# A change to a kernel

A Trainium2 kernel in raw Bass. Each change is traced through the code before it is run; then its result is given, and at the end why.

## The kernel

This version passes the check below. Parts that the changes do not touch are left out, as marked.

~~~python
from contextlib import ExitStack
from itertools import islice
import concourse.bass as bass
import numpy as np
from concourse import mybir
F32 = mybir.dt.float32
F32R = mybir.dt.float32r
BF16 = mybir.dt.bfloat16
I32 = mybir.dt.int32
U32 = mybir.dt.uint32
ALU = mybir.AluOpType
ACT = mybir.ActivationFunctionType
AX = mybir.AxisListType.X
P = 128
B = 4
T = 512
NT = T // P
D = 256
DC = D // P
HEADS = 16
HD = D // HEADS
EPS = 1e-5
INTER = 1024
FC = INTER // P
EXPERTS = 512
EC = EXPERTS // P
# ... lines 27 to 33 left out
        self.eng, self.sem, self.per = eng, sem, per
# ... lines 35 to 52 left out
class Scope:
    def __init__(self, nc, name, stack, pool=None):
        self.nc, self.name, self.stack, self.pool = nc, name, stack, pool
    def sb(self, name, shape, dt=F32):
        return self.stack.enter_context(self.nc.sbuf_tensor(f"{self.name}_{name}", shape, dt))
    def sem(self, name):
        if self.pool is None:
            return self.stack.enter_context(self.nc.semaphore(f"{self.name}_{name}"))
        self.pool.append(self.nc.alloc_semaphore(name=f"{self.name}_{name}"))
        return self.pool[-1]
# ... lines 63 to 67 left out
    def __init__(self, s, tiles=NT):
        self.tiles = tiles
# ... lines 70 to 90 left out
def norm_apply(dve, x, b, nb, xn, first=0):
    for t in range(NT):
        last = dve.tensor_scalar(xn[:, t, :], x[:, 4 * b + t, :], nb.mv[:, first + t, 0:1], nb.y[:, first + t:first + t + 1],
                                 ALU.subtract, ALU.mult)
# ... lines 95 to 100 left out
class Halves:
    def __init__(self, high, low):
        self.high, self.low = high, low
# ... lines 104 to 123 left out
def expert_feed_forward(nc, name, g, w, sources=None, load_later=()):
    w_gate, w_up, w_down, w_de, w_ue, wq, kb = (w[n] for n in ("gate", "up", "down", "de", "ue", "wq", "kb"))
    x, ps, ident = g["x"], g["ps"], g["ident"]
    ROWS = [0, 2, 1, 3]
    ROW_BANK = [4, 6, 6, 4]
    NCH = FC + EC
    U = NT
    K8 = TOPK
    RING, LAG = 4, 3
    CHUNKS = B * NCH
    with ExitStack() as stack:
# ... lines 135 to 139 left out
        H = INTER // 2
        left, right, first, second, both = slice(0, H), slice(H, INTER), slice(0, FC // 2), slice(FC // 2, FC), slice(None)
# ... lines 142 to 192 left out
        w_high, w_low = s.sem("w_high"), s.sem("w_low")
        block = stack.enter_context(nc.Block())
        @block.sync
        def _(sp):
            for k, (key, halves, at) in enumerate(parts):
                if k == N_WTS:
                    sp.wait_ge(transposed, 2)
                sp.dma_start(raw[k][:], sources[key][at]).then_inc(part_in[k], 16)
            for dst, src, sem in load_later:
                sp.dma_start(dst, src).then_inc(sem, 16)
        @block.tensor
        def _(pe):
            def weights(key, after=False):
                found = [k for k, part in enumerate(parts) if part[0] == key]
                if found:
                    pe.wait_ge(w_low, found[-1 if after else 0] + 1)
            def rows(k):
# ... lines 210 to 214 left out
                transpose_row(pe, ps, ROW_BANK[k], xn[:, k % 2, :, :], ident).then_inc(transposed, 1)
# ... lines 216 to 261 left out
            def down(b, j):
# ... lines 263 to 270 left out
                pe.wait_ge(low_done, NCH * b + j + 1)
# ... lines 272 to 297 left out
        def _(act):
            def cut(k):
                if k < len(parts):
                    key, halves, at = parts[k]
                    act.wait_ge(part_in[k], 16)
                    act.activation(halves.high[at], raw[k][:], ACT.Copy).then_inc(w_high, 1)
            def high_row(k):
                act.wait_ge(transposed, k + 1)
                act.activation(xT.high[:, :, ROWS[k], :], ps[:, ROW_BANK[k]:ROW_BANK[k] + DC, :], ACT.Copy).then_inc(xh_ready, 1)
            def copy_queries(k):
                act.wait_ge(q_ready, k + 1)
                act.activation(qT[k][:, :], ps[:, ROW_BANK[k], :], ACT.Copy).then_inc(qt_ready, 1)
            def copy_scores(k):
                act.wait_ge(r_ready, k + 1)
                act.activation(scores[:, NT * ROWS[k]:NT * ROWS[k] + NT, :],
                               ps[:, ROW_BANK[k] + 1, :].rearrange("p (t k) -> p t k", t=NT), ACT.Copy).then_inc(r_free, 1)
            def high_part(n):
                act.wait_ge(prod_done, n + 1)
                at_least(act, down_done, n - RING + 1)
                act.activation(hc.high[:, n % RING, :], h[:, n % RING, :], ACT.Copy).then_inc(high_done, 1)
# ... lines 318 to 348 left out
        def _(pool):
# ... lines 350 to 356 left out
            for k, (key, halves, at) in enumerate(parts):
                pool.wait_ge(w_high, k + 1)
                pool.tensor_tensor(halves.low[at], raw[k][:], halves.high[at], ALU.subtract).then_inc(w_low, 1)
            for b in range(B):
                for j in range(NCH):
                    n = NCH * b + j
                    pool.wait_ge(high_done, n + 1)
                    pool.tensor_tensor(hc.low[:, j % RING, :], h[:, j % RING, :], hc.high[:, j % RING, :],
                                       ALU.subtract).then_inc(low_done, 1)
# ... lines 366 to 371 left out
        def _(dve):
            c = Chain(dve, route_steps, 54)
            def take(k):
                dve.wait_ge(xh_ready, k + 1)
                dve.tensor_tensor(xT.low[:, :, ROWS[k], :], ps[:, ROW_BANK[k]:ROW_BANK[k] + DC, :], xT.high[:, :, ROWS[k], :],
                                  ALU.subtract).then_inc(xl_ready, 1)
# ... lines 378 to 473 left out
            def add_to_x(b):
                dve.wait_ge(down_done, NCH * (b + 1))
# ... lines 476 to 490 left out
            if parts:
                dve.wait_ge(w_low, N_H)
            for b in range(B):
                if b > 0:
                    c.resume(b)
                for j in range(NCH):
                    product(b, j)
                    if parts and b == 0 and j == FC - 2:
                        dve.wait_ge(w_low, N_WTS)
# ... lines 500 to 511 left out
UNIT = 4
DATA = 48
class Jobs:
    def __init__(self):
        self.number, self.bank, self.freed_by, self.count, self.before = {}, {}, {}, {}, {}
# ... lines 517 to 520 left out
        self.turns[engine] = self.turns.get(engine, 0) + 1
        self.freed_by[job], self.count[job] = engine, self.turns[engine]
        self.before[job] = self.in_bank.get(bank)
        self.in_bank[bank] = job
# ... lines 525 to 534 stand in the diff
    LAG, PVLAG = 7, 1
    RING = PVLAG + 2
    SC, CTX, MISC = 4, 6, 7
    CHUNKS = ["q0", "k0", "q1", "k1"] if causal else ["q0", "k0", "q1"]
    NCH = len(CHUNKS)
    rows_of = {ch: P if causal or ch[0] == "q" else KH * HD for ch in CHUNKS}
    n_v = KH * HD
    VJ = 2 if causal else 1
    jobs = Jobs()
    early, at = [], [([], []) for _ in range(STEPS + LAG + PVLAG + 7)]
    def projections(b):
        for k, ch in enumerate(CHUNKS):
            parts = ["plain"] if causal else ["plain", "swapped"]
            for m, part in enumerate(parts):
                yield k, m, ("project", b, ch, part)
    for c in range(DC):
        early.append(("rows", 0, c))
# ... lines 552 to 583 left out
    def emptied_by(job):
# ... lines 585 to 587 left out
        return "dve" if kind == "values" and causal else "act"
    for k, job in enumerate([j for j in early if j[0] != "high"]):
        jobs.add(job, (MISC, 6, 5, 4, 3, 2)[k % 6], emptied_by(job))
    n_early = len(jobs.number)
    for both in at:
        for half in both:
            for job in half:
                if job[0] not in ("high", "context"):
                    jobs.add(job, MISC, emptied_by(job))
    with ExitStack() as stack:
        s = Scope(nc, name, stack, g["to_clear"])
        nb0, nb = NormBuffers(Scope(nc, name + "_first", stack), NT), NormBuffers(s, (B - 1) * NT)
        minus = s.sb("minus", [P, (B - 1) * NT])
        xn = s.sb("xn", [P, NT, D])
        xT = Halves(s.sb("xh", [P, DC, T], F32R), s.sb("xl", [P, DC, T], F32R))
# ... lines 603 to 619 stand in the diff
        ctxT = s.sb("ctxT", [P, DC, T])
        norm0_steps, norm_steps, den_steps = s.sem("norm0_steps"), s.sem("norm_steps"), s.sem("den_steps")
        stats_ready, xn_ready, w_high, w_low = s.sem("stats_ready"), s.sem("xn_ready"), s.sem("w_high"), s.sem("w_low")
        filled, const_ready, const_loaded = s.sem("filled"), s.sem("const_ready"), s.sem("const_loaded")
        ready, free = s.sem("ready"), {"dve": s.sem("free_dve"), "act": s.sem("free_act")}
        xh_ready, high_ready, low_ready = s.sem("xh_ready"), s.sem("high_ready"), s.sem("low_ready")
        rotated, turned = s.sem("rotated"), s.sem("turned")
        stack_loaded, m_loaded = [s.sem("stack_loaded0"), s.sem("stack_loaded1")], s.sem("m_loaded")
        r1_ready, r1_free = s.sem("r1_ready"), s.sem("r1_free")
        s_ready, exp_done, pv_done = s.sem("s_ready"), s.sem("exp_done"), s.sem("pv_done")
# ... lines 630 to 635 stand in the diff
                at_least(eng, stack_loaded[half], loads[half] * b)
        def wait_weights(eng, sem, n):
            if causal:
                eng.wait_ge(sem, n)
            else:
                eng.wait_ge(g["arrived"]["att1"], g["loads"]["att1"])
        FIRST, REST = 16 * (len(load_first) - (1 if causal else 0)), 16 * len(load_rest)
        def width1(qt):
# ... lines 644 to 689 stand in the diff
                sp.dma_start(dst, src).then_inc(rest_in, 16)
# ... lines 691 to 705 stand in the diff
            later = iter(load_later)
            for b in range(B):
# ... lines 708 to 721 stand in the diff
                prev = jobs.before[job]
                if prev is not None:
                    pe.wait_ge(free[jobs.freed_by[prev]], jobs.count[prev])
                return ps[:, jobs.bank[job], :]
            def rows(b, c):
                bank = take_bank(("rows", b, c))
                pe.wait_ge(xn_ready, b + 1)
                for t in range(NT):
                    last = pe.transpose(bank[:, t * P:(t + 1) * P], xn[:, t, c * P:(c + 1) * P], ident[:, :])
                last.then_inc(ready, 1)
            def wait_rows(b):
                job = ("rows", b, DC - 1)
                pe.wait_ge(free["dve"], jobs.count[job])
            def project(b, ch, kind):
                wt = cut["w" + ch[0] + ("2" if kind == "swapped" else "")]
                pe.wait_ge(w_low, names.index("w" + ch[0] + ("2" if kind == "swapped" else "")) + 1)
# ... lines 738 to 746 left out
            def values(b, v):
                pe.wait_ge(w_low, len(names))
# ... lines 749 to 751 left out
                for m in range(per):
                    t = per * v + m
                    for c in range(DC):
                        for k, (xp, wp) in enumerate(products(xT, cut["wv"])):
# ... lines 756 to 758 left out
            def scores1(n):
                u, qt = n // 2 // NT, n // 2 % NT
                b = u // 4
# ... lines 762 to 799 stand in the diff
                pe.wait_ge(exp_done, UNIT * (s3 + 1))
                if kt == 0:
                    at_least(pe, ctx_out, u)
                    job = ("values", b, VJ - 1)
                    pe.wait_ge(free[jobs.freed_by[job]], jobs.count[job])
                for j in range(UNIT):
                    hd = UNIT * (u % 4) + j
                    last = pe.matmul(ps[SLOT * j:SLOT * (j + 1), CTX, T - width2(kt):T], va[:, b % 2, kt, hd % KH, :],
                                     pr[:, s3 % RING, j, 0:width2(kt)], start=kt == 0, stop=kt == NT - 1,
                                     skip_group_check=True)
                last.then_inc(pv_done, 1)
            def maxima(u):
                bank = take_bank(("maxima", u))
                pe.wait_ge(r1_free, 2 * NT * (u + 1))
                pe.transpose(bank[0:16, 0:P], negm[:, u % 2, :], ident[:, :]).then_inc(ready, 1)
# ... lines 815 to 835 left out
            def do(job):
                kind, *a = job
                if kind == "rows":
                    rows(*a)
                elif kind == "project":
                    project(*a)
                elif kind == "values":
                    values(*a)
                elif kind == "maxima":
                    maxima(*a)
                elif kind == "flip":
                    flip(*a)
                elif kind == "merge":
                    merge(*a)
                elif kind == "out":
                    out(*a)
            wait_weights(pe, first_in, FIRST)
            for job in early:
                do(job)
# ... lines 855 to 861 stand in the diff
                if s1 < STEPS and s1 % (PER_B // 2) == 0:
                    half = s1 % PER_B // (PER_B // 2)
                    pe.wait_ge(stack_loaded[half], loads[half] * (s1 // PER_B + 1))
                if 0 <= s2 < STEPS and s2 % NT == 0:
                    pe.wait_ge(m_loaded, 32 * (s2 // NT + 1))
                for half in range(2):
# ... lines 868 to 871 left out
                    if causal and s1 < STEPS:
                        masks1(2 * s1 + half)
                    if causal and 0 <= s2 < STEPS:
# ... lines 875 to 883 left out
        def _(act):
            def rows(b, c):
                act.wait_ge(ready, jobs.number[("rows", b, c)])
# ... lines 887 to 889 left out
                act.activation(xT.high[:, c, :], ps[:, jobs.bank[("rows", b, c)], :], ACT.Copy).then_inc(xh_ready, 1)
            def project(b, ch, kind):
                job, k, n = ("project", b, ch, kind), CHUNKS.index(ch), rows_of[ch]
                if causal:
                    stacked(act, b)
                    act.wait_ge(ready, jobs.number[job])
                    act.activation(part.high[0:n, k, :], ps[0:n, jobs.bank[job], :], ACT.Identity,
                                   bias=w["bqk"][0:n, k:k + 1]).then_inc(high_ready, 1)
                elif kind == "swapped":
                    at_least(act, turned, NCH * b + k - 1)
                    act.wait_ge(ready, jobs.number[job])
                    act.activation(rot[0:n, k % 2, :], ps[0:n, jobs.bank[job], :], ACT.Copy).then_inc(free["act"], 1)
            def high(b, ch):
                k, n = CHUNKS.index(ch), rows_of[ch]
                stacked(act, b)
                act.wait_ge(turned, NCH * b + k + 1)
                act.activation(part.high[0:n, k, :], qk[0:n, k, :], ACT.Copy).then_inc(high_ready, 1)
            def values(b, v):
                if not causal:
                    job = ("values", b, v)
                    if b >= 2:
                        act.wait_ge(pv_done, PER_B * (b - 1))
                    act.wait_ge(ready, jobs.number[job])
                    act.activation(va[:, b % 2, :, :, 0:HD],
                                   ps[:, jobs.bank[job], 0:NT * n_v].rearrange("p (t h d) -> p t h d", t=NT, h=KH),
                                   ACT.Copy).then_inc(free["act"], 1)
            def maxima(u):
                at_least(act, m_loaded, 32 * (u - 1))
                act.wait_ge(ready, jobs.number[("maxima", u)])
                act.activation(mT[:, u % 2, :], ps[0:16, MISC, 0:P], ACT.Copy).then_inc(free["act"], 1)
            def context(u):
# ... lines 921 to 923 left out
                act.activation(ctxs[:, :], ps[:, CTX, :], ACT.Copy).then_inc(ctx_out, 1)
            def merge(b, c):
# ... lines 926 to 928 left out
                act.activation(ctxT[:, c, :], ps[:, MISC, :], ACT.Copy).then_inc(free["act"], 1)
            def do(job):
                kind, *a = job
                if kind == "rows":
                    rows(*a)
                elif kind == "project":
                    project(*a)
                elif kind == "high":
                    high(*a)
                elif kind == "values":
                    values(*a)
                elif kind == "maxima":
                    maxima(*a)
                elif kind == "context":
                    context(*a)
                elif kind == "merge":
# ... lines 945 to 951 stand in the diff
                act.activation(cut[n].high[:], w[n][:], ACT.Copy).then_inc(w_high, 1)
            for job in early:
                do(job)
            for t, (middle, end) in enumerate(at):
                s2 = t - LAG
                for half, todo in enumerate((middle, end)):
                    if 0 <= s2 < STEPS:
                        at_least(act, pv_done, s2 - RING + 1)
                        n = width2(s2 % NT)
                        for k in range(2):
                            j = 2 * half + k
                            act.wait_ge(s_ready, UNIT * s2 + j + 1)
                            act.activation(pr[:, s2 % RING, j, 0:n], ps[:, SC + k, 0:n], ACT.Exp,
                                           scale=HD ** -0.5).then_inc(exp_done, 1)
                    for job in todo:
                        do(job)
        @block.gpsimd
        def _(pool):
# ... lines 970 to 975 stand in the diff
                sin = w["sin" + ch[0]]
                pool.wait_ge(free["act"], jobs.count[("project", b, ch, "swapped")])
                pool.tensor_tensor(rot[0:n, k % 2, :], rot[0:n, k % 2, :], sin[0:n, :], ALU.mult).then_inc(rotated, 1)
                if b == 0:
                    return
                pool.wait_ge(free["dve"], jobs.count[("project", b, ch, "plain")])
                pool.wait_ge(rotated, NCH * b + k + 1)
                pool.tensor_tensor(qk[0:n, k, :], qk[0:n, k, :], rot[0:n, k % 2, :], ALU.add).then_inc(turned, 1)
            def low(b, ch):
                k, n = CHUNKS.index(ch), rows_of[ch]
                stacked(pool, b)
                pool.wait_ge(high_ready, NCH * b + k + 1)
                pool.tensor_tensor(part.low[0:n, k, :], qk[0:n, k, :], part.high[0:n, k, :], ALU.subtract).then_inc(low_ready, 1)
            def normalise(b):
                pool.wait_ge(stats_ready, 1)
                pool.wait_ge(ready, jobs.number[("rows", b - 1, DC - 1)])
# ... lines 992 to 1004 left out
            if causal:
                add_bias(0)
                add_bias(1)
            for t, both in enumerate(at):
                for half in both:
                    for job in half:
                        if not causal and job[0] == "project" and job[3] == "swapped":
                            turn(job[1], job[2])
                        if job[0] == "high":
                            low(job[1], job[2])
                if t % PER_B == 6 and 2 <= t // PER_B + 2 < B:
                    normalise(t // PER_B + 2)
                    if causal:
                        add_bias(t // PER_B + 2)
# ... lines 1019 to 1026 stand in the diff
            def rows(b, c):
                job = ("rows", b, c)
                dve.wait_ge(xh_ready, DC * b + c + 1)
                dve.tensor_tensor(xT.low[:, c, :], ps[:, jobs.bank[job], :], xT.high[:, c, :], ALU.subtract).then_inc(free["dve"], 1)
            def project(b, ch, kind):
                job, k, n = ("project", b, ch, kind), CHUNKS.index(ch), rows_of[ch]
                if causal:
                    dve.wait_ge(high_ready, NCH * b + k + 1)
                    dve.scalar_tensor_tensor(part.low[0:n, k, :], ps[0:n, jobs.bank[job], :], w["bqk"][0:n, k:k + 1],
                                             part.high[0:n, k, :], ALU.add, ALU.subtract).then_inc(free["dve"], 1)
                elif kind == "plain":
                    if b > 0:
                        dve.wait_ge(low_ready, NCH * (b - 1) + k + 1)
                    dve.wait_ge(ready, jobs.number[job])
                    dve.tensor_tensor(qk[0:n, k, :], ps[0:n, jobs.bank[job], :], w["cos" + ch[0]][0:n, :],
                                      ALU.mult).then_inc(free["dve"], 1)
            def values(b, v):
                if causal:
                    job = ("values", b, v)
                    if b >= 2:
                        dve.wait_ge(pv_done, PER_B * (b - 1))
# ... lines 1048 to 1052 left out
            def turned0(ch):
                k, n = CHUNKS.index(ch), rows_of[ch]
                dve.wait_ge(free["dve"], jobs.count[("project", 0, ch, "plain")])
                dve.wait_ge(rotated, k + 1)
                dve.tensor_tensor(qk[0:n, k, :], qk[0:n, k, :], rot[0:n, k % 2, :], ALU.add).then_inc(turned, 1)
            def low0(ch):
                k, n = CHUNKS.index(ch), rows_of[ch]
                dve.wait_ge(high_ready, k + 1)
                dve.tensor_tensor(part.low[0:n, k, :], qk[0:n, k, :], part.high[0:n, k, :], ALU.subtract).then_inc(low_ready, 1)
            def flip(u):
# ... lines 1063 to 1068 left out
                grp = u % 4
# ... lines 1070 to 1078 left out
            def do(job):
# ... lines 1080 to 1090 left out
                elif kind == "high" and a[0] == 0:
                    turned0(a[1])
                    low0(a[1])
            def row_max(n):
                u, qt, half = n // 2 // NT, n // 2 % NT, n % 2
                if u >= 2 and n % (2 * NT) == 0:
                    dve.wait_ge(ready, jobs.number[("maxima", u - 2)])
                dve.wait_ge(r1_ready, 2 * n + 2)
                m = negm[:, u % 2, :].rearrange("p (e c) -> p e c", e=2)[:, :, NT * half + qt]
                dve.tensor_reduce(m, ps[:, 2 * half:2 * half + 2, 0:width1(qt)], AX, ALU.max, negate=True).then_inc(r1_free, 1)
            if causal:
                dve.wait_ge(x0_in, 16)
            c0 = Chain(dve, norm0_steps, NormBuffers.steps(NT))
            c0.start(0)
            norm_stats(dve, c0, g, 0, nb0)
            c0.end()
# ... lines 1107 to 1113 stand in the diff
            c = Chain(dve, norm_steps, NormBuffers.steps((B - 1) * NT))
            c.start(0)
            norm_stats(dve, c, g, 1, nb)
            c.end()
            dve.tensor_scalar(minus[:, :], nb.mv[:, :, 0], -1.0, None, ALU.mult).then_inc(stats_ready, 1)
            for t, (middle, end) in enumerate(at):
                for half, todo in enumerate((middle, end)):
# ... lines 1121 to 1124 left out
def feature_attention(nc, name, g):
    x, ps, ident = g["x"], g["ps"], g["ident"]
    with ExitStack() as stack:
# ... lines 1128 to 1132 left out
        pr = s.sb("probs", [P, DC, D])
# ... lines 1134 to 1141 left out
        def _(pe):
# ... lines 1143 to 1167 left out
            transpose_row(pe, ps, 1, xn, ident).then_inc(tr_ready, 1)
            with pe.Fori(1, B) as b:
                energy(b)
                result(b - 1)
                transpose_row(pe, ps, 1, xn, ident).then_inc(tr_ready, 1)
            result(B - 1)
        @block.scalar
        def _(act):
            def exp_and_copy(b):
# ... lines 1177 to 1181 left out
                act.activation(xT[:, :, :], ps[:, 1:3, :], ACT.Copy).then_inc(xt_ready, 1)
            def copy_attention(b):
                act.wait_ge(at_ready, b + 1)
                act.activation(attT[:, :, :], ps[:, 3, :].rearrange("p (j i) -> p j i", j=DC), ACT.Copy).then_inc(attt_ready, 1)
# ... lines 1186 to 1233 left out
def feed_forward_and_scan(nc, name, g, raw, w_down, scan, out):
    x, ps, ident = g["x"], g["ps"], g["ident"]
    w_act, w_rec, w_val = scan["act"], scan["rec"], scan["val"]
    PASSES = 2 * B
    CHUNKS = FC * PASSES
# ... lines 1239 to 1288 left out
    with ExitStack() as stack:
# ... lines 1290 to 1314 left out
        w_high, w_low, consts = s.sem("w_high"), s.sem("w_low"), s.sem("consts")
# ... lines 1316 to 1323 left out
        peak_steps, divided, scan_steps, filled = s.sem("peak_steps"), s.sem("divided"), s.sem("scan_steps"), s.sem("filled")
        out_steps = s.sem("out_steps")
        block = stack.enter_context(nc.Block())
        H = INTER // 2
        both, left, right = slice(None), slice(0, H), slice(H, INTER)
        parts = [("gate", (both, both, left)), ("up", (both, both, left)), ("gate", (both, both, right)), ("up", (both, both, right))]
        @block.sync
        def _(sp):
            for b in range(B):
                sp.wait_ge(x_done, B + b + 1)
                sp.dma_start(out[:, NT * b:NT * (b + 1), :], x[:, NT * b:NT * (b + 1), :]).then_inc(stored, 16)
            sp.wait_ge(stored, 16 * B)
        @block.tensor
        def _(pe):
# ... lines 1338 to 1342 left out
            def row(kind, k, c):
# ... lines 1344 to 1348 left out
            def act_gate(b, part):
                bank = take_bank(("act", b, part))
                if part == 0:
                    pe.wait_ge(free["act"], jobs.count[("row", "s", b, DC - 1)])
# ... lines 1353 to 1365 left out
            def value(b, m):
                bank = take_bank(("out", b, m))
                pe.wait_ge(filled, b + 1)
# ... lines 1369 to 1384 left out
            def chunk(n):
                p, j = n // FC, n % FC
                bank = 2 * (n % 2)
                if j == 0:
                    pe.wait_ge(free["dve"], jobs.count[("row", "f", p, DC - 1)])
                if n in (0, FC // 2):
                    pe.wait_ge(w_low, 2 if n == 0 else 4)
# ... lines 1392 to 1424 left out
        def _(act):
            cs, cr = Chain(act, act_steps, 1), Chain(act, r_steps, 2)
            def row(kind, k, c):
                job = ("row", kind, k, c)
                act.wait_ge(ready, jobs.number[job])
                if kind == "f":
                    act.activation(xT.high[:, k % 2, c, :], ps[:, jobs.bank[job], :], ACT.Copy).then_inc(xh_ready, 1)
                else:
                    act.activation(xs[:, c, 1:T + 1], ps[:, jobs.bank[job], :], ACT.Copy).then_inc(free["act"], 1)
# ... lines 1434 to 1439 left out
            def square(b):
# ... lines 1441 to 1443 left out
                act.activation(sq[:, :, :], z[:, :, :], ACT.Square, bias=halfone[:, 1:2]).then_inc(sq_ready, 1)
# ... lines 1445 to 1477 left out
            for n, at in parts:
                act.activation(halves[n].high[at], raw[n][at], ACT.Copy).then_inc(w_high, 1)
# ... lines 1480 to 1492 left out
        def _(pool):
# ... lines 1494 to 1508 left out
            for k, (n, at) in enumerate(parts):
                pool.wait_ge(w_high, k + 1)
                pool.tensor_tensor(halves[n].low[at], raw[n][at], halves[n].high[at], ALU.subtract).then_inc(w_low, 1)
# ... lines 1512 to 1515 left out
        def _(dve):
            c = Chain(dve, sel_steps, 11)
            cp, cx, co = Chain(dve, peak_steps, 2), Chain(dve, scan_steps, 4 * (S1 - 1 + len(TREE) + 1)), Chain(dve, out_steps, 2)
            def row(kind, k, c):
                job = ("row", kind, k, c)
                dve.wait_ge(xh_ready, DC * k + c + 1)
                dve.tensor_tensor(xT.low[:, k % 2, c, :], ps[:, jobs.bank[job], :], xT.high[:, k % 2, c, :],
                                  ALU.subtract).then_inc(free["dve"], 1)
# ... lines 1524 to 1574 left out
            def fill(b):
# ... lines 1576 to 1579 left out
                dve.sem_inc(filled, 1)
# ... lines 1581 to 1654 left out
            for n in range(SLOTS):
# ... lines 1656 to 1663 left out
                if n == FC:
                    dve.wait_ge(w_low, len(parts))
# ... lines 1666 to 1668 left out
def stages(nc, a, out):
    with ExitStack() as stack:
        def place(names, into):
            return {n: into.enter_context(nc.sbuf_tensor("sb_" + n, list(a[n].shape), a[n].dtype)) for n in names}
# ... lines 1673 to 1679 stand in the diff
        scan = ["s_act", "s_rec", "s_val"]
        sb, loads = {}, {}
        sb.update(place([*common, "f0_kb"], stack))
        def place_halves(names, into):
            return {n: Halves(*(into.enter_context(nc.sbuf_tensor(f"{n}_{part}", list(a[n].shape), F32R))
                                for part in ("high", "low"))) for n in names}
# ... lines 1686 to 1692 left out
            loads[key] = 16 * len(names)
            return [(sb[n][:], a[n], arrived[key]) for n in names]
        g = dict(x=x, to_clear=[], ps=ps, arrived=arrived, loads=loads, ident=sb["ident"], identb=sb["identb"],
# ... lines 1696 to 1702 stand in the diff
                      [*[(sb[n][:], a[n]) for n in rest_names], (x[:, NT:, :], a["x"][:, NT:, :])],
                      loading(["iota", "rankw", "f0_kb"], "router"))
        high_end = stack.enter_context(ExitStack())
        for n in att1:
            sb[n] = high_end.enter_context(nc.sbuf_tensor("sb_" + n, list(a[n].shape), a[n].dtype, side="right"))
# ... lines 1708 to 1715 left out
        sb.update(place([*scan, "f1_down"], stack))
        with nc.Block() as block:
            @block.sync
            def _(sp):
                for dst, src, sem in loading(scan, "scan"):
                    sp.dma_start(dst, src).then_inc(sem, 16)
        with ExitStack() as staged:
            sb.update(place(ffn1, staged))
# ... lines 1724 to 1727 left out
        high_end.close()
        feed_forward_and_scan(nc, "tail", g, w_of("f1_", ffn1), sb["f1_down"], w_of("s_", scan), out)
def bf16_bits(v):
# ... lines 1731 to 1743 stand in the diff
    turn = {}
    for which, heads in (("q", HEADS // 2), ("k", 4)):
        d = head_rows(heads) % HD
        sign = np.where(d % 2 == 0, -1.0, 1.0)
# ... lines 1748 to 1756 stand in the diff
    }
def rows(w):
    return np.ascontiguousarray(w.reshape(w.shape[0] // P, P, w.shape[1]).transpose(1, 0, 2))
def swapped(w):
    return w.reshape(w.shape[0], -1, 2)[:, :, ::-1].reshape(w.shape)
def laid_out(v):
    half = INTER // 2
    member = np.array([4 * (P * hf + p) + r for hf in range(2) for r in range(4) for p in range(P)])
    paired = np.array([2 * p + part for part in range(2) for p in range(P)])
    kb = np.zeros((P, B, P), np.float32)
# ... lines 1767 to 1770 left out
    eight, four = head_rows(HEADS // 2), head_rows(4)
    order = np.concatenate([eight, P + eight])
    bq, bk = bqkv[:D][order], bqkv[D:2 * D][order]
    return {
        "x": np.ascontiguousarray(v["L0_attn_a_x"].reshape(B * NT, P, D).transpose(1, 0, 2)),
        "a0_wq": rows(wqkv[:, 0:D][:, order]), "a0_wk": rows(wqkv[:, D:2 * D][:, order]), "a0_wv": rows(wqkv[:, 2 * D:]),
        "a0_bqk": np.ascontiguousarray(np.stack([bq[:P], bk[:P], bq[P:], bk[P:]], 1)), "a0_bv": np.tile(bqkv[2 * D:], (P, 1)),
        "a0_wo": rows(v["L0_attn_a_Wout"].T), "a0_bo": np.tile(v["L0_attn_a_b_out"], (P, 1)),
# ... lines 1779 to 1804 left out
~~~

## The check

Each version is built for the chip and then run in the instruction-level simulator with its race detector on. The run must end, and the outputs must be finite and agree with the reference within bounds. A version can fail by a data race, a semaphore race, a deadlock, NaN or inf, wrong values, a read of memory that it has not written, or a refusal by the build. The simulator fills memory that was never written with NaN and refuses most reads of bytes that still belong to an earlier tile.

## Change 1, to the kernel above

~~~diff
--- before.py
+++ after.py
@@ -525,10 +525,11 @@
 def attention(nc, name, g, w, causal, load_first=(), load_rest=(), load_later=()):
     x, ps, ident, identb = g["x"], g["ps"], g["ident"], g["identb"]
     KH = HEADS if causal else 4
-    KT = KH // 2
+    KGROUPS = 2 if causal else 1
+    KT = KH // 2 // KGROUPS
+    KBUFS = KGROUPS + 1
     FILLED = DATA + (2 if causal else 0)
-    MROW = P // 2 - 1
-    ROWS1, ROWS2 = MROW, MROW + 1
+    ROWS1 = P - 2
     UNITS = B * HEADS // UNIT
     PER_B = HEADS // UNIT * NT
     STEPS = UNITS * NT
@@ -603,17 +604,17 @@
         names = ["wq", "wk", "wv"] if causal else ["wq", "wq2", "wk", "wk2", "wv"]
         cut = {n: Halves(s.sb(n + "_high", w[n].shape, F32R), s.sb(n + "_low", w[n].shape, F32R)) for n in names}
         part = Halves(s.sb("part_high", [P, NCH, T], F32R), s.sb("part_low", [P, NCH, T], F32R))
-        qs, ks = s.sb("qs", [P, 2, HEADS // 2, T], F32R), s.sb("ks", [P, 2, KT, T], F32R)
-        ones = s.sb("ones", [HEADS, T], F32R)
-        zeros = s.sb("zeros", [P, T], F32R)
+        qs, ks = s.sb("qs", [P, 2, HEADS // 2, T], F32R), s.sb("ks", [P, KBUFS, 2 * KT, T], F32R)
+        cleared = s.sem("cleared")
+        pr = s.sb("probs", [P, RING, UNIT, T])
+        ones, zeros = pr[0:HEADS, 0, 0, :].bitcast(F32R), pr[:, 0, 1, :].bitcast(F32R)
         if causal:
-            bias = Halves(s.sb("bias_high", [HEADS, T], F32R), s.sb("bias_low", [HEADS, T], F32R))
+            slope = Halves(pr[0:HEADS, 0, 2, :].bitcast(F32R), pr[0:HEADS, 0, 3, :].bitcast(F32R))
         else:
             qk, rot = s.sb("qk", [P, NCH, T]), s.sb("rot", [P, 2, T])
         va = s.sb("va", [P, 2, NT, KH, SLOT])
         negm = s.sb("negm", [P, 2, 16])
         mT = s.sb("mT", [16, 2, P], F32R)
-        pr = s.sb("probs", [P, RING, UNIT, T])
         ctxs = s.sb("ctxs", [P, T])
         rden = s.sb("rden", [P, NT, UNIT])
         ctx = s.sb("ctx", [P, NT, D])
@@ -630,6 +631,7 @@
         ctx_out, x_done, biased = s.sem("ctx_out"), s.sem("x_done"), s.sem("biased")
         x0_in, first_in, rest_in = s.sem("x0_in"), s.sem("first_in"), s.sem("rest_in")
         block = stack.enter_context(nc.Block())
+        CONSTS = 4 + 4 * KBUFS + (2 * KBUFS + 8 if causal else 0)
         loads = [16 * 6 * sum(ch[1] == str(half) for ch in CHUNKS) for half in range(2)]
         def stacked(eng, b):
             for half in range(2):
@@ -644,46 +646,59 @@
             return (qt + 1) * P if causal else T
         def width2(kt):
             return T - kt * P if causal else T
-        def key_tile(hd):
-            return (hd % KH) // 2
+        def keys(b, hd):
+            tile = hd % KH // 2
+            return (KGROUPS * b + tile // KT) % KBUFS, hd % 2 * KT + tile % KT
+        def tiles_of(dst, e):
+            return slice(KT * e, KT * (e + 1)) if dst is ks else slice(0, HEADS // 2)
+        def bufs_of(dst):
+            return KBUFS if dst is ks else 2
         @block.sync
         def _(sp):
             def stacks(b, k):
                 ch = CHUNKS[k]
-                if b >= 2:
-                    done = PER_B * (b - 2) + PER_B // 2 * (int(ch[1]) + 1)
-                    sp.wait_ge(s_ready, 4 * (done if causal or ch[0] == "q" else PER_B * (b - 1)))
+                half_b = 2 * b + int(ch[1])
+                if ch[0] == "q":
+                    buf, used = b % 2, half_b - 4
+                elif causal:
+                    buf, used = half_b % KBUFS, half_b - KBUFS
+                else:
+                    buf, used = b % 2, 2 * b - 3
+                if used >= 0:
+                    sp.wait_ge(s_ready, 4 * (PER_B // 2) * (used + 1))
                 if causal:
                     sp.wait_ge(free["dve"], jobs.count[("project", b, ch, "plain")])
                 else:
                     sp.wait_ge(low_ready, NCH * b + k + 1)
                 dst = qs if ch[0] == "q" else ks
                 n, half = rows_of[ch] // HD // 2, rows_of[ch] // 2
-                first = 4 * int(ch[1])
+                first = 4 * int(ch[1]) if ch[0] == "q" else 0
                 parts = [part.high, part.low, part.high] if ch[0] == "q" else [part.high, part.high, part.low]
                 for r, src in enumerate(parts):
                     for e in range(2):
-                        sp.dma_start(dst[64 * e + 16 * r:64 * e + 16 * r + 16, b % 2, first:first + n, :].bitcast(F32),
+                        f = first + tiles_of(dst, e).start
+                        sp.dma_start(dst[64 * e + 16 * r:64 * e + 16 * r + 16, buf, f:f + n, :].bitcast(F32),
                                      src[half * e:half * (e + 1), k, :].bitcast(F32)).then_inc(stack_loaded[int(ch[1])], 16)
             def maxima(u):
                 b, grp = u // 4, u % 4
                 sp.wait_ge(free["act"], jobs.count[("maxima", u)])
                 for e in range(2):
-                    row = 64 * e + MROW
+                    row = ROWS1 + e
                     sp.dma_start(qs[row:row + 1, b % 2, 2 * grp:2 * grp + 2, :].bitcast(F32),
                                  mT[8 * e:8 * e + 8, u % 2, :].bitcast(F32)).then_inc(m_loaded, 16)
-            def ones_rows(dst, r0, n):
-                tiles = KT if dst is ks else HEADS // 2
+            def same_rows(dst, rows, n, src):
                 for e in range(2):
-                    for buf in range(2):
-                        sp.dma_start(dst[64 * e + r0:64 * e + r0 + n, buf, :, :].bitcast(F32),
-                                     ones[0:n * tiles, :].bitcast(F32)).then_inc(const_loaded, 16)
+                    tiles = tiles_of(dst, e)
+                    for buf in range(bufs_of(dst)):
+                        sp.dma_start(dst[rows[e]:rows[e] + n, buf, tiles, :].bitcast(F32),
+                                     src[0:n * (tiles.stop - tiles.start), :].bitcast(F32)).then_inc(const_loaded, 16)
             def zero_rows(dst):
-                tiles = KT if dst is ks else HEADS // 2
                 for e in range(2):
-                    for buf in range(2):
-                        sp.dma_start(dst[64 * e + FILLED:64 * e + MROW, buf, :, :].bitcast(F32),
-                                     zeros[0:(MROW - FILLED) * tiles, :].bitcast(F32)).then_inc(const_loaded, 16)
+                    tiles = tiles_of(dst, e)
+                    rows = slice(64 * e + FILLED, 64 if e == 0 else ROWS1 + 1 if dst is ks else ROWS1)
+                    for buf in range(bufs_of(dst)):
+                        sp.dma_start(dst[rows, buf, tiles, :].bitcast(F32),
+                                     zeros[0:(rows.stop - rows.start) * (tiles.stop - tiles.start), :].bitcast(F32)).then_inc(const_loaded, 16)
             for k, (dst, src) in enumerate(load_first):
                 sp.dma_start(dst, src).then_inc(x0_in if causal and k == 0 else first_in, 16)
             for dst, src in load_rest:
@@ -691,15 +706,17 @@
             sp.wait_ge(filled, 4)
             zero_rows(ks)
             zero_rows(qs)
-            ones_rows(ks, MROW, 1)
+            sp.wait_ge(cleared, 2)
+            same_rows(ks, (ROWS1, ROWS1 + 1), 1, ones)
             if causal:
-                ones_rows(qs, DATA, 2)
+                sp.wait_ge(first_in, FIRST)
+                same_rows(ks, (DATA, 64 + DATA), 2, w["place"])
                 sp.wait_ge(const_ready, 2)
-                for r, src in enumerate((bias.high, bias.low)):
+                for r, src in enumerate((slope.high, slope.low)):
                     for e in range(2):
                         for buf in range(2):
                             row = 64 * e + DATA + r
-                            sp.dma_start(ks[row:row + 1, buf, :, :].bitcast(F32),
+                            sp.dma_start(qs[row:row + 1, buf, :, :].bitcast(F32),
                                          src[8 * e:8 * e + 8, :].bitcast(F32)).then_inc(const_loaded, 16)
             for k in range(NCH):
                 stacks(0, k)
@@ -708,14 +725,14 @@
                 for grp in range(4):
                     maxima(4 * b + grp)
                     if b + 1 < B:
-                        for k in ([0, 1], range(2, NCH), [], [])[grp]:
+                        for k in ([0, 1], [2], range(3, NCH), [])[grp]:
                             stacks(b + 1, k)
                     for dst, src, sem in islice(later, 1):
                         sp.dma_start(dst, src).then_inc(sem, 16)
             assert not list(later)
             sp.wait_ge(m_loaded, 32 * UNITS)
             stacked(sp, B)
-            sp.wait_ge(const_loaded, 16 * (24 if causal else 12))
+            sp.wait_ge(const_loaded, 16 * CONSTS)
         @block.tensor
         def _(pe):
             def take_bank(job):
@@ -762,38 +779,30 @@
                 at_least(pe, r1_free, n - 1)
                 for k in range(2):
                     hd = UNIT * (u % 4) + 2 * (n % 2) + k
-                    e = 64 * k
-                    last = pe.matmul(ps[:, 2 * (n % 2) + k, 0:width1(qt)], qs[e:e + ROWS1, b % 2, hd // 2, qt * P:(qt + 1) * P],
-                                     ks[e:e + ROWS1, b % 2, key_tile(hd), 0:width1(qt)], start=True, stop=True)
+                    last = pe.matmul(ps[:, 2 * (n % 2) + k, 0:width1(qt)], qs[0:ROWS1, b % 2, hd // 2, qt * P:(qt + 1) * P],
+                                     ks[(slice(0, ROWS1), *keys(b, hd), slice(0, width1(qt)))], start=True, stop=True)
                     if not causal:
                         last.then_inc(r1_ready, 1)
             def masks1(n):
                 qt = n // 2 % NT
-                for c in range(2):
-                    for k in range(2):
-                        last = pe.matmul(ps[:, 2 * (n % 2) + k, qt * P:(qt + 1) * P], identb[64 * k:64 * k + 64, c, :],
-                                         w["mask_qk"][64 * k:64 * k + 64, c, :], start=False, stop=c == 1, skip_group_check=True)
-                        if c == 1:
-                            last.then_inc(r1_ready, 1)
+                for k in range(2):
+                    pe.matmul(ps[:, 2 * (n % 2) + k, qt * P:(qt + 1) * P], identb[:, :], w["mask_qk"][:, :],
+                              start=False, stop=True, skip_group_check=True).then_inc(r1_ready, 1)
             def scores2(m):
                 s2 = m // 2
                 u, kt = s2 // NT, s2 % NT
                 b = u // 4
                 for k in range(2):
                     hd = UNIT * (u % 4) + 2 * (m % 2) + k
-                    e = 64 * k
                     at_least(pe, exp_done, 2 * m + k - 1)
-                    last = pe.matmul(ps[:, SC + k, 0:width2(kt)], ks[e:e + ROWS2, b % 2, key_tile(hd), kt * P:(kt + 1) * P],
-                                     qs[e:e + ROWS2, b % 2, hd // 2, T - width2(kt):T], start=True, stop=True)
+                    last = pe.matmul(ps[:, SC + k, 0:width2(kt)], ks[(slice(0, P), *keys(b, hd), slice(kt * P, (kt + 1) * P))],
+                                     qs[:, b % 2, hd // 2, T - width2(kt):T], start=True, stop=True)
                     if not causal:
                         last.then_inc(s_ready, 1)
             def masks2():
-                for c in range(2):
-                    for k in range(2):
-                        last = pe.matmul(ps[:, SC + k, 0:P], identb[64 * k:64 * k + 64, c, :],
-                                         w["mask_kq"][64 * k:64 * k + 64, c, :], start=False, stop=c == 1, skip_group_check=True)
-                        if c == 1:
-                            last.then_inc(s_ready, 1)
+                for k in range(2):
+                    pe.matmul(ps[:, SC + k, 0:P], identb[:, :], w["mask_kq"][:, :],
+                              start=False, stop=True, skip_group_check=True).then_inc(s_ready, 1)
             def context(s3):
                 u, kt = s3 // NT, s3 % NT
                 b = u // 4
@@ -855,7 +864,7 @@
             wait_weights(pe, rest_in, REST)
             for who in free:
                 at_least(pe, free[who], max([jobs.count[j] for j in early if j in jobs.number and jobs.freed_by[j] == who], default=0))
-            pe.wait_ge(const_loaded, 16 * (24 if causal else 12))
+            pe.wait_ge(const_loaded, 16 * CONSTS)
             pe.wait_ge(filled, 4)
             for t, (middle, end) in enumerate(at):
                 s1, s2, s3 = t, t - LAG, t - LAG - PVLAG
@@ -945,7 +954,7 @@
                     merge(*a)
             wait_weights(act, first_in, FIRST)
             if causal:
-                act.activation(bias.high[:, :], w["bias"][:, :], ACT.Copy).then_inc(const_ready, 1)
+                act.activation(slope.high, w["slope"][:, :], ACT.Copy).then_inc(const_ready, 1)
             for n in names:
                 if n == "wv":
                     at_least(act, rest_in, REST)
@@ -970,6 +979,11 @@
             for k, n in enumerate(names):
                 pool.wait_ge(w_high, k + 1)
                 pool.tensor_tensor(cut[n].low[:], w[n][:], cut[n].high[:], ALU.subtract).then_inc(w_low, 1)
+                if k < 2:
+                    e = k
+                    pool.wait_ge(w_low, k + 1)
+                    pool.memset(ks[64 * (1 - e):64 * (2 - e), :, tiles_of(ks, e), :].bitcast(F32), 0.0).then_inc(cleared, 1)
+                    pool.wait_ge(cleared, k + 1)
             wait_weights(pool, rest_in, REST)
             def turn(b, ch):
                 k, n = CHUNKS.index(ch), rows_of[ch]
@@ -1019,8 +1033,8 @@
         @block.vector
         def _(dve):
             dve.memset(va[:, :, :, :, HD:SLOT], 0.0).then_inc(filled, 1)
-            dve.memset(ones[:, :].bitcast(F32), 1.0).then_inc(filled, 1)
-            dve.memset(zeros[:, :].bitcast(F32), 0.0).then_inc(filled, 1)
+            dve.memset(ones.bitcast(F32), 1.0).then_inc(filled, 1)
+            dve.memset(zeros.bitcast(F32), 0.0).then_inc(filled, 1)
             dve.wait_ge(filled, 3)
             dve.memset(va[:, :, :, :, HD:HD + 1], 1.0).then_inc(filled, 1)
             cden = Chain(dve, den_steps, 1)
@@ -1107,7 +1121,7 @@
             norm_apply(dve, x, 0, nb0, xn).then_inc(xn_ready, 1)
             if causal:
                 dve.wait_ge(const_ready, 1)
-                dve.tensor_tensor(bias.low[:, :], w["bias"][:, :], bias.high[:, :], ALU.subtract).then_inc(const_ready, 1)
+                dve.tensor_tensor(slope.low, w["slope"][:, :], slope.high, ALU.subtract).then_inc(const_ready, 1)
             wait_weights(dve, rest_in, REST)
             for job in early:
                 do(job)
@@ -1673,7 +1687,7 @@
         x = stack.enter_context(nc.sbuf_tensor("x", [P, B * NT, D], F32))
         ps = stack.enter_context(nc.psum_tensor("ps", [P, 8, T], F32))
         common = ["ident", "identb", "iota", "rankw"]
-        att0 = ["a0_wq", "a0_wk", "a0_bqk", "a0_wv", "a0_bv", "a0_bias", "a0_mask_qk", "a0_mask_kq", "a0_wo", "a0_bo"]
+        att0 = ["a0_wq", "a0_wk", "a0_bqk", "a0_wv", "a0_bv", "a0_slope", "a0_place", "a0_mask_qk", "a0_mask_kq", "a0_wo", "a0_bo"]
         ffn0 = ["f0_gate", "f0_up", "f0_down", "f0_de", "f0_ue"]
         att1 = ["a1_wq", "a1_wq2", "a1_wk", "a1_wk2", "a1_wv", "a1_wo", "a1_cosq", "a1_sinq", "a1_cosk", "a1_sink"]
         ffn1 = ["f1_gate", "f1_up"]
@@ -1696,7 +1710,7 @@
                  iota=sb["iota"], rankw=sb["rankw"])
         with ExitStack() as first:
             sb.update(place(att0, first))
-            first_names = ["ident", "a0_wq", "a0_wk", "a0_bqk", "a0_bias"]
+            first_names = ["ident", "a0_wq", "a0_wk", "a0_bqk", "a0_slope", "a0_place"]
             rest_names = [n for n in [*att0, "identb"] if n not in first_names]
             attention(nc, "attn0", g, w_of("a0_", att0), True,
                       [(x[:, 0:NT, :], a["x"][:, 0:NT, :]), *[(sb[n][:], a[n]) for n in first_names]],
@@ -1731,13 +1745,10 @@
     bits = v.astype(np.float32).view(np.uint32)
     bits = (bits + 0x7FFF + ((bits >> 16) & 1)) & np.uint32(0xFFFF0000)
     return (bits >> 16).astype(np.uint16)
-def in_halves(v):
-    return bf16_bits(np.tile(v.reshape(2, P // 2, P).transpose(1, 0, 2), (2, 1, 1)))
 def head_rows(heads):
     return np.array([HD * (2 * i + e) + d for e in range(2) for d in range(HD) for i in range(heads // 2)])
 def shape_constants():
     slopes = 1.0 / 2.0 ** (np.arange(1, HEADS + 1, dtype=np.float32) * np.float32(8.0 / HEADS))
-    bias = (np.arange(1 - T, 1, dtype=np.float32)[None, :] * slopes[:, None]).astype(np.float32)
     mask = np.triu(np.full((P, P), -BIG, np.float32), 1)
     freqs = (1.0 / 10000.0 ** (np.arange(HD // 2, dtype=np.float32) / (HD // 2))).astype(np.float32)
     angles = (np.arange(T, dtype=np.float32)[:, None] * freqs).astype(np.float64)
@@ -1748,9 +1759,10 @@
         turn["a1_cos" + which] = np.cos(angles).T[d // 2].astype(np.float32)
         turn["a1_sin" + which] = (np.sin(angles).T[d // 2] * sign[:, None]).astype(np.float32)
     return {
-        "ident": np.eye(P, dtype=np.float32), "identb": in_halves(np.eye(P, dtype=np.float32)),
-        "a0_mask_qk": in_halves(mask), "a0_mask_kq": in_halves(mask.T),
-        "a0_bias": np.float32(HD ** 0.5) * bias[np.array([2 * i + e for e in range(2) for i in range(HEADS // 2)])],
+        "ident": np.eye(P, dtype=np.float32), "identb": bf16_bits(np.eye(P, dtype=np.float32)),
+        "a0_mask_qk": bf16_bits(mask), "a0_mask_kq": bf16_bits(np.ascontiguousarray(mask.T)),
+        "a0_slope": np.tile((np.float32(HD ** 0.5) * slopes)[np.array([2 * i + e for e in range(2) for i in range(HEADS // 2)]), None], (1, T)),
+        "a0_place": np.tile(np.arange(1 - T, 1, dtype=np.float32), (8, 1)),
         "iota": bf16_bits(np.tile(np.arange(NKEYS, dtype=np.float32), (P, 1))),
         "rankw": bf16_bits(np.tile(TOPK - np.arange(TOPK, dtype=np.float32), (P, 1))),
         **turn,
~~~

### Trace

1. Hunks in order.
- Head: `KGROUPS`, `KT`, `KBUFS`, `ROWS1 = P - 2`; `MROW` and `ROWS2` go.
- Buffers: `ks` becomes `[P, KBUFS, 2 * KT, T]`; `ones`, `zeros`, `slope` become views of `pr` slot 0; semaphore `cleared`.
- `CONSTS`, and `keys`, `tiles_of`, `bufs_of`.
- Sync queue: `stacks` buffers and `s_ready` waits, `maxima` rows 126/127, `same_rows`, `zero_rows`, slope rows now in `qs`, `k1` stack moved to grp 2.
- Tensor: scores over 126 or 128 rows, masks as one matmul, wait on `CONSTS`.
- Scalar, Vector: `slope` in place of `bias`. GpSimd: two memsets of `ks`.
- Host: `a0_slope`, `a0_place`, `identb` and masks at `[P, P]`.

2. Shapes. Causal: KH 16, KGROUPS 2, KT 4, KBUFS 3, so `ks` is [128,3,8,512]. Otherwise KH 4, KT 2, KBUFS 2, `ks` [128,2,4,512].

3. Space in the causal stage, bytes per partition. Scope: minus 48, xn 4096, xT 8192, cut 12288, part 16384, qs 32768, ks 49152, va 16384 (with SLOT 32), negm 128, mT 1024, pr 24576, ctxs 2048, rden 64, ctx 4096, ctxT 4096: 175344. Weights: four of 2048, bqk 16, bv and bo 2048, slope 2048, place 2048, masks 512: 14864. With x 16384, ident 512 and identb 256 the sum is 207360. The limit is about 208 KiB, as the Trainium skill's SBUF page gives usable space. The roughly 5,500 left must hold iota, rankw, `f0_kb` and the norm buffers; `kb` in fp32 `(P, B, P)` would be 2048. The norm buffers and `NKEYS` are left out but hold a few words per tile. It appears to fit; this stays a small risk. In the second attention growth is 8 KiB minus 4 KiB, with `va` much smaller.

4. Is every byte of `ks` written before the matmul reads 128 rows? Even tiles 0..3: rows 0..47 stacks, 48..49 place, 50..63 `zero_rows`, 64..127 memset (e=0: `ks[64:128, :, 0:4]`), then row 126 ones. Odd tiles 4..7: rows 0..63 memset (e=1), 64..111 stacks, 112..113 place, 114..126 zeros, since `ROWS1 + 1` is exclusive at 127, and row 127 ones. All three buffers are covered by `:` and `range(bufs_of(dst))`. Second attention: FILLED 48, zeros 48..63 and 112..126; complete too.

5. `qs`: 0..47 and 64..111 queries, 48, 49, 112, 113 slope high and low, 50..63 and 114..125 zeros, 126 and 127 maxima. `scores1` reads 0:126 and so never needs the maxima; `scores2` reads all, after `pe.wait_ge(m_loaded, 32 * (s2 // NT + 1))`. For an even head, row 127 of `qs` meets a zero in `ks` and row 126 meets one. Values are finite, so no NaN comes from the zero products.

6. Write-write overlap on `ks`: row 126 of even tiles is memset and later set to one. Ordered? `sp.wait_ge(cleared, 2)` stands before `same_rows(ks, (ROWS1, ROWS1 + 1), 1, ones)`. The `zero_rows(ks)` issued before that wait touch rows 50..63 of tiles 0..3 and 114..126 of 4..7; the memsets touch 64..127 of 0..3 and 0..63 of 4..7. Disjoint. The tensor engine gets the memset bytes through `cleared`, the DMA, then `const_loaded`.

7. Can `cleared` stall? GpSimd waits `w_high` 1 and 2, raised by Scalar after `first_in`. The sync queue issued those loads first. Second attention waits on `arrived` loads from before. No cycle. The memset has no input and stays in SBUF, starting at partition 0 or 64. It writes an F32R tensor through an F32 view; whether the builder objects is not shown. Zero needs no rounding, and the DMAs use the same view.

8. DMA element counts: causal `qs` zeros e=0 are 14*8 = 112 source rows of 128, e=1 12*8 = 96; `ks` 14*4 and 13*4. Second attention: 16*8 = 128, 14*8, 16*2, 15*2. Place: `src[0:8]`, 8x512 into 2 rows by 4 tiles. Ones: 4 of 16 rows. All match.

9. CONSTS: zeros of ks 2*KBUFS, of qs 4, ones 2*KBUFS; causal adds place 2*KBUFS and slope 8. That is 30 causal, 12 otherwise; `4 + 4*3 + 6 + 8 = 30`, and 12. Agrees.

10. Place source: `first_names` holds `a0_place`; load_first has 7 entries, FIRST = 16*6, and x goes to `x0_in`. `sp.wait_ge(first_in, FIRST)` demands all six, so partial counts cannot pass.

11. Views of `pr`. Does the first `Exp` into `pr[:, 0, ...]` run while DMAs still read ones, zeros or slope? Scalar waits `s_ready`, raised by matmuls behind `pe.wait_ge(const_loaded, 16 * CONSTS)`. The Vector write of `slope.low` reaches the queue by `const_ready` 2. The memsets reach it by `filled` 4. Ordered on every schedule. `ones` and `zeros` are `j` 0 and 1, slope 2 and 3: disjoint.

12. Indices of key buffers. Write: k0 of b goes to `half_b % 3` = 2b mod 3, k1 to (2b+1) mod 3, at tiles `4e..4e+3`. Read: `(2*b + tile // 4) % 3` and `hd % 2 * 4 + tile % 4`. Head 9: tile 4, group 1, index 4; k1 holds head 9 as e=1, i=0, index 4. Same. Second attention: `2*b`-free, b mod 2 on both sides, tile // 2 = 0.

13. Reuse waits. PER_B 16, so half a batch is 8 steps, 32 `s_ready`. k1 of b=1: half_b 3, buffer 0, used 0, wait 32: half 0 finished. k0 of b=2: half_b 4, buffer 1, used 1, wait 64: half 1 finished. Last, k1 of b=3: half_b 7, buffer 1, used 4, wait 160. `scores1` of a half precedes its `scores2` on the tensor engine, and the Trainium skill's TensorE page has matmuls complete in program order. Queries use half_b - 4 as before. Second attention k: b=2, used 1, wait 64 = all of batch 0.

14. Does the new k1 wait deadlock? At grp 2 of batch b the queue waits `s_ready` 32*(2b+1), that is steps up to 16b+7, run at t = 16b+14. Those need maxima 4b and 4b+1, issued earlier in the same queue. Maxima 4b+3, behind the wait, is first needed at s2 = 16b+12, t = 16b+19. `stack_loaded[1]` for b+1 is needed at t = 16b+24. The k0 and q1 waits (64b) concern batch b-1 and are older still.

15. Does a projection of b+2 wait on that stack too early? `stacked(act, b)` for batch 2 needs k1 of batch 1, available after t=14. The placement of projections is left out. `normalise(2)` is queued at t=6 and needs `rows(1)`; `normalise(3)` at t=22 needs `rows(2)`, which suggests a 16-step period with batch 2 projected after t=16. Not proved by printed lines, but consistent.

16. Semaphore mixing: stacks of b+1 follow a projection that waited for all loads of b, so `stack_loaded` waits meet only their own increments. For `m_loaded`, the wait for u at t=4u+7 precedes the last `scores1` of u+1, on which maxima u+1 depends.

17. Masks: `identb.T @ mask` over 128 rows equals the sum of the two old 64-row products. The base matmul with `start=True` covers columns qt*P..; `start=False` adds. Each k raises `r1_ready` or `s_ready` once, so two per n as before. The `kq` mask is the transpose.

18. Bias value: slope (with factor sqrt(HD), order `2 * i + e`) times place (j-511) equals the old row. Slope is split high plus low, place is a small integer. Rows `8e..8e+7` land on tiles 0..7 for half e, and the opposite half of the key tile is zero, so the other head's slope does not enter.

19. Weighing: no fault followed from the printed lines. The riskiest new access is the reuse of `pr` slot 0 as constant source, closed by `pe.wait_ge(const_loaded, 16 * CONSTS)` ahead of every `s_ready`; the third key buffer is closed by `sp.wait_ge(s_ready, 4 * (PER_B // 2) * (used + 1))`. Remaining doubts are the tight SBUF total, the F32 memset of an F32R tensor and the unseen job placement. The forecast is a pass.

Verdict before the run: it passes the check (chance of passing: 79 in 100).

### Result

The version passed the check. It also gave the right result on a Trainium2 chip.

## Why change 1 passed

A near version failed with a data race:

~~~text
RaceCondition: Serialization hazard (Pool instruction with Q7 core 4 writing SBUF partitions 64-79 then Pool instruction with Q7 core 0 writing SBUF partitions 64-79): the earlier instruction is Pool instruction #6 and engine Pool is only synchronized with Pool instructions through #4 when the current instruction issues; two Q7 cores both reading, or both writing, the same 16 SBUF partitions at the same time can corrupt data and hang the Pool engine (seen on trn2 hardware). Make the Pool engine wait for the earlier instruction's completion before it issues the current one.
Earlier instruction:
[cut]
~~~

From that version to this one:

~~~diff
--- before.py
+++ after.py
@@ -696,5 +696,5 @@
                 for e in range(2):
                     tiles = tiles_of(dst, e)
-                    rows = slice(64 * e + FILLED, 64 if e == 0 else ROWS1)
+                    rows = slice(64 * e + FILLED, 64 if e == 0 else ROWS1 + 1 if dst is ks else ROWS1)
                     for buf in range(bufs_of(dst)):
                         sp.dma_start(dst[rows, buf, tiles, :].bitcast(F32),
@@ -980,8 +980,9 @@
                 pool.wait_ge(w_high, k + 1)
                 pool.tensor_tensor(cut[n].low[:], w[n][:], cut[n].high[:], ALU.subtract).then_inc(w_low, 1)
-                if k == 0:
-                    pool.memset(ks[64:P, :, tiles_of(ks, 0), :].bitcast(F32), 0.0).then_inc(cleared, 1)
-                if k == 1:
-                    pool.memset(ks[0:64, :, tiles_of(ks, 1), :].bitcast(F32), 0.0).then_inc(cleared, 1)
+                if k < 2:
+                    e = k
+                    pool.wait_ge(w_low, k + 1)
+                    pool.memset(ks[64 * (1 - e):64 * (2 - e), :, tiles_of(ks, e), :].bitcast(F32), 0.0).then_inc(cleared, 1)
+                    pool.wait_ge(cleared, k + 1)
             wait_weights(pool, rest_in, REST)
             def turn(b, ch):
~~~

Each partition set of `ks` is written once or in order, but the spot most likely to break was the GpSimd queue. `tensor_tensor(cut[n].low[:], ...)` starts at partition 0, so core 4 serves 64-79. The memset `ks[64 * (1 - e):64 * (2 - e), ...]` at k = 0 starts at 64, so core 0 serves 64-79. The bytes differ, yet two cores then work on the same 16 partitions.

The near version issued `pool.memset(ks[64:P, ...])` straight after the subtraction. Its message, core 4 writing 64-79 and then core 0, with Pool synchronized only through #4 and not #6, fits that subtraction and that memset: the k = 0 memset is the only Pool instruction among the differing lines that starts at 64, and the repair puts the wait it asks for between the two. The other hunk, in `zero_rows`, closes a separate gap that the message does not report: the near version never wrote row 126 of the odd-head tiles of `ks`, which `scores2` reads.

The rule comes from the message: Pool must wait for the earlier instruction's completion. The Trainium skill's GPSIMD page agrees that consecutive Pool instructions are no barrier between cores. Here `pool.wait_ge(w_low, k + 1)` supplies the wait before the memset, and `pool.wait_ge(cleared, k + 1)` holds the next subtraction, whose core 4 would meet core 0 of the k = 0 memset in the other direction. Keeping the first wait without the second was not run.

At k = 1 the memset starts at 0, so cores 0 to 3 keep their own partitions and the waits there are not needed for this hazard.

The trace in hindsight. The forecast was right. Steps 4, 6, 12 and 13 close coverage, overlap, key indices and buffer reuse, and step 11 the `pr` views. The space sum of 207360, the 30 and 12 constants and the wait of 160 all recount.

The main omission is in step 7: it notes a memset "starting at partition 0 or 64" and asks only about a stall and the F32 view. It never asks which Q7 cores serve partitions 64-127, nor why `pool.wait_ge(w_low, k + 1)` and `pool.wait_ge(cleared, k + 1)` were added.

Step 15 rested on left-out job placement, and step 3 on left-out sizes. The result settles that the space fits, that the F32 memset of an F32R tensor builds, and that the placement does not hang.

To carry over. When a change adds a GpSimd instruction starting at another partition than its neighbours, work out which Q7 core serves each 16 partitions and check for a completion wait on both sides, even if the tensors differ.
